# Attention-pooled user history scored by a batch-normalised three-layer MLP

A Trainium2 kernel in raw Bass, and a series of changes to it. Each change is traced through the code, then its result is given.

The 512 users are handled as 64 units of two quads. SP loads each unit's history into one of six slots, the PE projects it into `hist_ps`, and DVE masks each quad into one of twenty `kept` slots while summing it. The PE then forms keys, ACT applies the ReLU into `hidden`, and the PE sums the scores of four units at a time into `score_ps`. DVE takes the maximum, ACT the exponent, and GPSIMD (DVE for the last four units) splits the normalised weights into bf16 parts that `spread_attn` broadcasts to `attn_ps` (`key_ps` for late odd units), where `attended_sum` reduces them against `kept`. The MLP runs at the tail in two column ranges, reusing `hist_ps` and `score_ps`; explicit semaphores order the engines and their reuse of buffers.

## The inputs

The reference program's inputs, by name, type and shape:

~~~text
r_candidate_features: float32 [512, 128]
r_history_features: float32 [512, 200, 128]
r_history_length: int32 [512]
L0_rec_Wi: float32 [128, 64]
L0_rec_bi: float32 [64]
L0_rec_Wq: float32 [64, 64]
L0_rec_Wk: float32 [64, 64]
L0_rec_Wv: float32 [64]
L0_rec_W1: float32 [192, 128]
L0_rec_b1: float32 [128]
L0_rec_g1: float32 [128]
L0_rec_be1: float32 [128]
L0_rec_m1: float32 [128]
L0_rec_v1: float32 [128]
L0_rec_W2: float32 [128, 64]
L0_rec_b2: float32 [64]
L0_rec_g2: float32 [64]
L0_rec_be2: float32 [64]
L0_rec_m2: float32 [64]
L0_rec_v2: float32 [64]
L0_rec_W3: float32 [64, 32]
L0_rec_b3: float32 [32]
L0_rec_g3: float32 [32]
L0_rec_be3: float32 [32]
L0_rec_m3: float32 [32]
L0_rec_v3: float32 [32]
L0_rec_Wo: float32 [32, 1]
L0_rec_bo: float32 [1]
~~~

## The kernel

This version passes the check below.

~~~python
from contextlib import ExitStack
import concourse.bass as bass
from concourse import mybir
F32 = mybir.dt.float32
BF16 = mybir.dt.bfloat16
I32 = mybir.dt.int32
ALU = mybir.AluOpType
ACT = mybir.ActivationFunctionType
USERS, SEQ, FEAT, EMB = 512, 200, 128, 64
HID1, HID2, HID3 = 128, 64, 32
BN_EPS = 1e-05
MASKED = -1e30
HALF = USERS // 2
QUADS = HALF // 2
QCOLS = 2 * SEQ
UNITS = QUADS // 2
SB_QUADS = 8
SB_UNITS = SB_QUADS // 2
UNIT_PAIRS = 4
SUPERBLOCKS = QUADS // SB_QUADS
LAST = SUPERBLOCKS - 1
LOAD_SLOTS = 6
KEPT_SLOTS = 20
HID_SLOTS = 2 * SB_QUADS
DELAY = 9
SCORE_AT = SB_UNITS + 1
MAX_AT = SCORE_AT + 1
WARMUPS = 8
MORE_WARMUPS = 6
GAP_WARMUPS = 4
TAIL_WARMUPS = 3
COPIES = 3
TILE_ROWS = 8
FREE_AT = UNITS - DELAY
PART_UNITS = UNITS - 8
MLP_PARTS = (slice(0, UNIT_PAIRS * PART_UNITS), slice(UNIT_PAIRS * PART_UNITS, HALF))
PARAM_COLS = {}
_at = 0
for _name, _width in (("wi", EMB), ("wiT", FEAT), ("wk2", 2 * EMB), ("wq2", 2 * EMB), ("bi", 1), ("wv", 1),
                      ("keep1", 1), ("keep2", 1), ("row", 1), ("w1", 3 * HID1), ("w2", HID2), ("w3", HID3), ("wo", 1),
                      ("bo", 1), ("b", 3), ("g", 3), ("be", 3), ("m", 3), ("v", 3)):
    PARAM_COLS[_name] = (_at, _width)
    _at += _width
PARAMS = _at
EARLY = PARAM_COLS["w1"][0]
def build(nc, hist_dram, cand_dram, params_dram, lens_dram, out_dram):
    with ExitStack() as ctx:
        def sb(name, shape, dt=F32):
            return ctx.enter_context(nc.sbuf_tensor(name, shape, dt))
        def psum(name, shape):
            return ctx.enter_context(nc.psum_tensor(name, shape, F32))
        def sem(name):
            return ctx.enter_context(nc.semaphore(name))
        params = sb("params", [128, PARAMS])
        def param(name, rows=slice(0, 128)):
            at, width = PARAM_COLS[name]
            return params[rows, at:at + width]
        def key_weights(h):
            at = PARAM_COLS["wk2"][0]
            return params[64 * h:64 * h + 64, at:at + EMB]
        history = sb("history", [128, LOAD_SLOTS, 2, 4, SEQ])
        candT = sb("candT", [128, 2, QUADS, 2])
        row_item = sb("row_item", [128, 2 * TILE_ROWS, EMB])
        warmup = sb("warmup", [128, QCOLS], BF16)
        lens_raw = sb("lens_raw", [128, HALF + SUPERBLOCKS], I32)
        lens = sb("lens", [128, HALF + SUPERBLOCKS])
        pair_len = lens[:, 0:HALF]
        row_len = lens[:, HALF:HALF + SUPERBLOCKS]
        folded = sb("folded", [128, EMB])
        wv_rows = sb("wv_rows", [128, 2, 4, 32])
        cand = sb("cand", [128, HALF])
        query_bias = sb("query_bias", [128, 1])
        query = sb("query", [128, HALF])
        item = sb("item", [128, SEQ])
        spread = sb("spread", [128, 2 * TILE_ROWS, EMB], BF16)
        hidden = sb("hidden", [128, HID_SLOTS, 2, SEQ])
        kept = sb("kept", [128, KEPT_SLOTS, 2, SEQ])
        scratch = sb("scratch", [128, 2, 2, SEQ])
        mask_bias = sb("mask_bias", [128, 2, SEQ])
        scores = sb("scores", [128, 2, SEQ])
        neg_max = sb("neg_max", [128, 2])
        weights = sb("weights", [128, 2, SEQ])
        weight_sum = sb("weight_sum", [128, 2])
        inv_sum = sb("inv_sum", [128, 2])
        part_a = sb("part_a", [128, SEQ], BF16)
        part_b = sb("part_b", [128, SEQ], BF16)
        attn = sb("attn", [128, SEQ])
        rest = sb("rest", [128, SEQ])
        parts = sb("parts", [128, 2, SEQ], BF16)
        hist_sum = sb("hist_sum", [128, HALF])
        attended = sb("attended", [128, HALF])
        interest = sb("interest", [128, HALF])
        average = sb("average", [128, HALF])
        inv_len = sb("inv_len", [128, HALF])
        count = sb("count", [128, HALF])
        bn_scale = sb("bn_scale", [128, 3])
        bn_shift = sb("bn_shift", [128, 3])
        bn_power = sb("bn_power", [128, 3])
        x1 = sb("x1", [HID1, 2, HALF])
        x2 = sb("x2", [HID2, 2, HALF])
        x3 = sb("x3", [HID3, 2, HALF])
        table_loader = sb("table_loader", [1, 1])
        result = sb("result", [1, 2, HALF])
        hist_ps = psum("hist_ps", [128, 2, 512])
        key_ps = psum("key_ps", [128, 2, 512])
        score_ps = psum("score_ps", [128, 2, 512])
        attn_ps = psum("attn_ps", [128, 2, 512])
        w1 = param("w1").rearrange("p (c n) -> p c n", c=3)
        z1 = hist_ps[:, :, 0:HALF]
        z2, z3, z4 = (score_ps[0:n, bank, :].rearrange("p (h n) -> p h n", h=2)
                      for n, bank in ((HID2, 0), (HID3, 0), (1, 1)))
        def attn_banks(unit):
            return key_ps if unit >= FREE_AT and unit % 2 == 1 else attn_ps
        def key_banks(unit):
            return hist_ps if unit == UNITS - 1 else key_ps
        warmup_cleared = sem("warmup_cleared")
        early_landed = sem("early_landed")
        late_landed = sem("late_landed")
        cand_landed = sem("cand_landed")
        lens_landed = sem("lens_landed")
        batch_landed = [sem(f"batch_landed{i}") for i in range(LOAD_SLOTS)]
        first_quad_landed = sem("first_quad_landed")
        item_made = sem("item_made")
        row_item_made = sem("row_item_made")
        spread_made = sem("spread_made")
        wv_steps = sem("wv_steps")
        wv_ready = sem("wv_ready")
        lens_ready = sem("lens_ready")
        folded_product = sem("folded_product")
        folded_ready = sem("folded_ready")
        bias_product = sem("bias_product")
        bias_ready = sem("bias_ready")
        query_product = sem("query_product")
        query_ready = sem("query_ready")
        cand_product = sem("cand_product")
        cand_ready = sem("cand_ready")
        hist_ready = sem("hist_ready")
        masked_summed = sem("masked_summed")
        key_ready = sem("key_ready")
        relu_done = sem("relu_done")
        scored = sem("scored")
        mask_ready = sem("mask_ready")
        max_ready = sem("max_ready")
        exp_done = sem("exp_done")
        inv_ready = sem("inv_ready")
        split_steps = sem("split_steps")
        parts_ready = sem("parts_ready")
        attn_spread = sem("attn_spread")
        attn_summed = sem("attn_summed")
        bn_steps = sem("bn_steps")
        bn_ready = sem("bn_ready")
        count_ready = sem("count_ready")
        inv_len_ready = sem("inv_len_ready")
        mean_steps = sem("mean_steps")
        average_ready = sem("average_ready")
        interest_ready = sem("interest_ready")
        z1_ready = sem("z1_ready")
        x1_ready = sem("x1_ready")
        z2_ready = sem("z2_ready")
        x2_ready = sem("x2_ready")
        z3_ready = sem("z3_ready")
        x3_ready = sem("x3_ready")
        z4_ready = sem("z4_ready")
        result_ready = sem("result_ready")
        result_stored = sem("result_stored")
        block = ctx.enter_context(nc.Block())
        def wait(eng, semaphore, value):
            if value > 0:
                eng.wait_ge(semaphore, value)
        @block.sync
        def _(sp):
            def load(unit):
                wait(sp, hist_ready, 2 * (unit - LOAD_SLOTS + 1))
                slot = unit % LOAD_SLOTS
                sp.dma_start(history[:, slot, :, :, :].rearrange("f h p s -> f (h p s)"),
                             hist_dram[unit, :, :]).then_inc(batch_landed[slot], 16)
            hist_quads = hist_dram[0, :, :].rearrange("f (h p s) -> f h p s", h=2, p=4)
            sp.dma_start(history[:, 0, :, 0:2, :], hist_quads[:, :, 0:2, :]).then_inc(first_quad_landed, 16)
            sp.dma_start(history[:, 0, :, 2:4, :], hist_quads[:, :, 2:4, :]).then_inc(batch_landed[0], 16)
            sp.dma_start(candT[:, :, :, :].rearrange("f h g v -> f (h g v)"), cand_dram).then_inc(cand_landed, 16)
            for unit in range(1, UNITS):
                load(unit)
                if unit == LOAD_SLOTS - 1:
                    sp.dma_start(params[:, EARLY:PARAMS], params_dram[:, EARLY:PARAMS]).then_inc(late_landed, 16)
            sp.wait_ge(result_ready, 2)
            sp.dma_start(out_dram.rearrange("(a n) -> a n", a=1), result[:, :, :].rearrange("a h n -> a (h n)")).then_inc(result_stored, 16)
            sp.wait_ge(result_stored, 16)
        @block.gpsimd
        def _(pool):
            pool.iota(item[:, :], pattern=[[1, SEQ]], base=0, channel_multiplier=0,
                      allow_small_or_imprecise_dtypes=True).then_inc(item_made, 1)
            pool.iota(row_item[:, :, :], pattern=[[1, 2 * TILE_ROWS], [0, EMB]], base=0, channel_multiplier=0,
                      allow_small_or_imprecise_dtypes=True).then_inc(row_item_made, 1)
            pool.memset(wv_rows[:, :, :, :], 0.0).then_inc(wv_steps, 1)
            pool.wait_ge(wv_steps, 1)
            for v in range(2):
                wv_view = wv_rows[:, v, :, :].rearrange("p k (c n) -> p k c n", n=TILE_ROWS)
                for j in range(2):
                    rows = wv_view[64 * j:64 * j + 64, :, 0:COPIES, :]
                    pool.affine_select(out=rows, in_=rows, compare_op=ALU.not_equal, fill=1.0, base=j ^ v,
                                       pattern=[[2, 4], [0, COPIES], [-1, TILE_ROWS]],
                                       channel_multiplier=0).then_inc(wv_steps, 1)
            pool.wait_ge(wv_steps, 5)
            pool.wait_ge(early_landed, 16)
            pool.tensor_scalar(wv_rows[:, :, :, :], wv_rows[:, :, :, :], param("wv"), 1.0, ALU.mult, ALU.mult).then_inc(wv_ready, 1)
            pool.wait_ge(row_item_made, 1)
            pool.tensor_scalar(spread[:, :, :], row_item[:, :, :], param("row"), 1.0,
                               ALU.is_equal, ALU.mult).then_inc(spread_made, 1)
            def mask(j):
                wait(pool, max_ready, j - 1)
                pool.tensor_scalar(mask_bias[:, j % 2, :], item[:, :], row_len[:, j:j + 1], MASKED,
                                   ALU.is_ge, ALU.mult).then_inc(mask_ready, 1)
            def split(j):
                bank = j % 2
                done = 4 * j
                pool.wait_ge(inv_ready, j + 1)
                wait(pool, parts_ready, j)
                pool.tensor_scalar(attn[:, :], weights[:, bank, :], inv_sum[:, bank:bank + 1], 1.0,
                                   ALU.mult, ALU.mult).then_inc(split_steps, 1)
                pool.tensor_scalar(part_a[:, :], weights[:, bank, :], inv_sum[:, bank:bank + 1], param("keep1"),
                                   ALU.mult, ALU.mult).then_inc(split_steps, 1)
                pool.wait_ge(split_steps, done + 2)
                pool.tensor_tensor(rest[:, :], attn[:, :], part_a[:, :], ALU.subtract).then_inc(split_steps, 1)
                pool.wait_ge(split_steps, done + 3)
                pool.tensor_scalar(part_b[:, :], rest[:, :], param("keep2"), 1.0,
                                   ALU.mult, ALU.mult).then_inc(split_steps, 1)
                pool.wait_ge(split_steps, done + 4)
                wait(pool, attn_spread, SB_UNITS * (j - 1))
                pool.tensor_tensor(parts[:, bank, :], rest[:, :], part_b[:, :], ALU.subtract).then_inc(parts_ready, 1)
            pool.wait_ge(lens_ready, 1)
            mask(0)
            mask(1)
            pool.tensor_scalar(count[:, :], pair_len, float(SEQ), 0.0, ALU.min, ALU.max).then_inc(count_ready, 1)
            pool.wait_ge(late_landed, 16)
            pool.memset(bn_power[:, :], -0.5).then_inc(bn_steps, 1)
            pool.tensor_scalar(bn_scale[:, :], param("v"), BN_EPS, None, ALU.add).then_inc(bn_steps, 1)
            pool.tensor_tensor(bn_shift[:, :], param("b"), param("m"), ALU.subtract).then_inc(bn_steps, 1)
            pool.wait_ge(bn_steps, 3)
            pool.tensor_tensor(bn_scale[:, :], bn_scale[:, :], bn_power[:, :], ALU.pow).then_inc(bn_steps, 1)
            pool.wait_ge(bn_steps, 4)
            pool.tensor_tensor(bn_scale[:, :], bn_scale[:, :], param("g"), ALU.mult).then_inc(bn_steps, 1)
            pool.wait_ge(bn_steps, 5)
            pool.tensor_tensor(bn_shift[:, :], bn_shift[:, :], bn_scale[:, :], ALU.mult).then_inc(bn_steps, 1)
            pool.wait_ge(bn_steps, 6)
            pool.tensor_tensor(bn_shift[:, :], bn_shift[:, :], param("be"), ALU.add).then_inc(bn_ready, 1)
            for j in range(LAST):
                split(j)
                if j + 2 <= LAST:
                    mask(j + 2)
        @block.scalar
        def _(act):
            def relu(unit):
                act.wait_ge(key_ready, unit + 1)
                wait(act, scored, unit // SB_UNITS - 1)
                banks = key_banks(unit)
                for at in range(2):
                    g = 2 * unit + at
                    for v in range(2):
                        act.activation(hidden[:, g % HID_SLOTS, v, :], banks[:, v, at * SEQ:(at + 1) * SEQ], ACT.Relu,
                                       bias=query[:, 2 * g + v:2 * g + v + 1]).then_inc(relu_done, 1)
            def exponent(j):
                bank = j % 2
                act.wait_ge(max_ready, j + 1)
                wait(act, parts_ready, j - 1)
                act.activation(weights[:, bank, :], scores[:, bank, :], ACT.Exp, bias=neg_max[:, bank:bank + 1], scale=-1.0,
                               accum_out=weight_sum[:, bank:bank + 1]).then_inc(exp_done, 1)
            def mlp_stage(n, stage):
                pairs = MLP_PARTS[n]
                if stage == 1:
                    act.wait_ge(bn_ready, 1)
                    act.wait_ge(z1_ready, n + 1)
                    act.activation(x1[:, :, pairs], z1[:, :, pairs], ACT.Relu, bias=bn_shift[:, 0:1],
                                   scale=bn_scale[:, 0:1]).then_inc(x1_ready, 1)
                if stage == 2:
                    act.wait_ge(z2_ready, n + 1)
                    act.activation(x2[:, :, pairs], z2[:, :, pairs], ACT.Relu, bias=bn_shift[0:HID2, 1:2],
                                   scale=bn_scale[0:HID2, 1:2]).then_inc(x2_ready, 1)
                if stage == 3:
                    act.wait_ge(z3_ready, n + 1)
                    act.activation(x3[:, :, pairs], z3[:, :, pairs], ACT.Relu, bias=bn_shift[0:HID3, 2:3],
                                   scale=bn_scale[0:HID3, 2:3]).then_inc(x3_ready, 1)
                if stage == 4:
                    act.wait_ge(z4_ready, n + 1)
                    act.activation(result[:, :, pairs], z4[:, :, pairs], ACT.Sigmoid,
                                   bias=param("bo", slice(0, 1))).then_inc(result_ready, 1)
            act.dma_start(params[:, 0:EARLY], params_dram[:, 0:EARLY]).then_inc(early_landed, 16)
            act.dma_start(lens_raw[:, :], lens_dram).then_inc(lens_landed, 16)
            act.wait_ge(bias_product, 1)
            act.activation(query_bias[:, :], attn_ps[:, 1, 0:1], ACT.Copy).then_inc(bias_ready, 1)
            act.wait_ge(query_product, 1)
            act.wait_ge(bias_ready, 1)
            act.activation(query[:, :], attn_ps[:, 0, 0:HALF], ACT.Identity, bias=query_bias[:, 0:1]).then_inc(query_ready, 1)
            act.wait_ge(cand_product, 1)
            act.activation(cand[:, :], score_ps[:, 0, 0:HALF], ACT.Identity, bias=param("bi")).then_inc(cand_ready, 1)
            act.wait_ge(query_ready, 1)
            for unit in range(UNITS):
                j, at = divmod(unit + 1 - MAX_AT, SB_UNITS)
                relu(unit)
                if at == 0 and j >= 0:
                    exponent(j)
            exponent(LAST)
            act.activation(table_loader[:, :], param("bo", slice(0, 1)), ACT.Sigmoid)
            for stage in range(1, 4):
                mlp_stage(0, stage)
            mlp_stage(1, 1)
            mlp_stage(1, 2)
            mlp_stage(0, 4)
            mlp_stage(1, 3)
            mlp_stage(1, 4)
        @block.tensor
        def _(pe):
            def keep_busy(bank=1):
                pe.matmul(score_ps[:, bank, 0:QCOLS], warmup[:, 0:128], warmup[:, :], start=True, stop=True)
            def queries():
                for name in ("wk2", "wq2"):
                    product = pe.matmul(attn_ps[:, 1, 0:1], param(name, slice(0, EMB)), param("bi", slice(0, EMB)),
                                        start=(name == "wk2"), stop=(name == "wq2"))
                product.then_inc(bias_product, 1)
                pe.wait_ge(cand_landed, 16)
                pe.wait_ge(folded_ready, 1)
                by_column = attn_ps[:, 0, 0:HALF].rearrange("p (g v) -> p g v", v=2)
                for v in range(2):
                    for j in range(2):
                        product = pe.matmul(by_column[64 * j:64 * j + 64, :, v], folded[:, :], candT[:, j ^ v, :, v],
                                            start=True, stop=True)
                product.then_inc(query_product, 1)
                for h in range(2):
                    product = pe.matmul(score_ps[64 * h:64 * h + 64, 0, 0:HALF], param("wi"),
                                        candT[:, h, :, :].rearrange("f g v -> f (g v)"), start=True, stop=True)
                product.then_inc(cand_product, 1)
            def project(g):
                unit, at = divmod(g, 2)
                slot = unit % LOAD_SLOTS
                if g == 0:
                    pe.wait_ge(first_quad_landed, 16)
                elif at == 0 or g == 1:
                    pe.wait_ge(batch_landed[slot], 16 * (unit // LOAD_SLOTS + 1))
                wait(pe, masked_summed, 2 * (g - 1))
                for h in range(2):
                    product = pe.matmul(hist_ps[64 * h:64 * h + 64, g % 2, 0:QCOLS], param("wi"),
                                        history[:, slot, h, 2 * at:2 * at + 2, :].rearrange("f p s -> f (p s)"),
                                        start=True, stop=True)
                product.then_inc(hist_ready, 1)
            def keys(unit):
                first = 2 * unit % KEPT_SLOTS
                pe.wait_ge(masked_summed, 4 * (unit + 1))
                if unit < UNITS - 1:
                    wait(pe, relu_done, 4 * unit)
                banks = key_banks(unit)
                for j in range(2):
                    for h in range(2):
                        product = pe.matmul(banks[64 * j:64 * j + 64, h ^ j, 0:QCOLS], key_weights(h),
                                            kept[64 * h:64 * h + 64, first:first + 2, h ^ j, :], start=True, stop=True)
                product.then_inc(key_ready, 1)
            def score(j):
                pe.wait_ge(relu_done, 2 * SB_QUADS * (j + 1))
                wait(pe, max_ready, j - 1)
                for k in range(4):
                    for c in range(4):
                        quad = (SB_QUADS * j + 2 * k + c // 2) % HID_SLOTS
                        product = pe.matmul(score_ps[32 * c:32 * c + 32, j % 2, 0:SEQ], wv_rows[:, c % 2, k, :],
                                            hidden[:, quad, c % 2, :], start=(k == 0), stop=(k == 3))
                product.then_inc(scored, 1)
            def spread_attn(unit):
                j, k = divmod(unit, SB_UNITS)
                if k == 0:
                    pe.wait_ge(parts_ready, j + 1)
                if unit == FREE_AT:
                    pe.wait_ge(relu_done, 4 * (UNITS - 1))
                else:
                    wait(pe, attn_summed, UNIT_PAIRS * (unit - 1 if unit > FREE_AT else unit))
                banks = attn_banks(unit)
                for v in range(2):
                    for at in range(2):
                        rows = slice(64 * at, 64 * at + 64)
                        for h in range(2):
                            product = pe.matmul(banks[64 * h:64 * h + 64, at, v * SEQ:(v + 1) * SEQ],
                                                spread[rows, TILE_ROWS * v + 2 * k + h, :], parts[rows, j % 2, :],
                                                start=True, stop=True)
                product.then_inc(attn_spread, 1)
            def mlp_stage(n, stage):
                pairs = MLP_PARTS[n]
                if stage == 0:
                    pe.wait_ge(late_landed, 16)
                    pe.wait_ge(average_ready, n + 1)
                    for c, x in ((1, cand), (2, average)):
                        for h in range(2):
                            rows = slice(64 * h, 64 * h + 64)
                            pe.matmul(z1[:, h, pairs], w1[rows, c, :], x[rows, pairs],
                                      start=(c == 1), stop=False, skip_group_check=True)
                if stage == 1:
                    pe.wait_ge(interest_ready, n + 1)
                    for h in range(2):
                        rows = slice(64 * h, 64 * h + 64)
                        product = pe.matmul(z1[:, h, pairs], w1[rows, 0, :], interest[rows, pairs],
                                            start=False, stop=True, skip_group_check=True)
                    product.then_inc(z1_ready, 1)
                if stage == 2:
                    pe.wait_ge(x1_ready, n + 1)
                    pe.matmul(z2[:, :, pairs], param("w2"), x1[:, :, pairs], start=True, stop=True).then_inc(z2_ready, 1)
                if stage == 3:
                    pe.wait_ge(x2_ready, n + 1)
                    pe.matmul(z3[:, :, pairs], param("w3", slice(0, HID2)), x2[:, :, pairs],
                              start=True, stop=True).then_inc(z3_ready, 1)
                if stage == 4:
                    pe.wait_ge(max_ready, SUPERBLOCKS)
                    pe.wait_ge(x3_ready, n + 1)
                    pe.matmul(z4[:, :, pairs], param("wo", slice(0, HID3)), x3[:, :, pairs],
                              start=True, stop=True).then_inc(z4_ready, 1)
            pe.wait_ge(warmup_cleared, 1)
            for _ in range(WARMUPS):
                keep_busy()
            pe.wait_ge(early_landed, 16)
            pe.matmul(attn_ps[:, 0, 0:EMB], param("wiT", slice(0, EMB)), param("wq2", slice(0, EMB))[:, 0:EMB],
                      start=True, stop=True).then_inc(folded_product, 1)
            for _ in range(MORE_WARMUPS):
                keep_busy()
            for unit in range(UNITS):
                project(2 * unit)
                if unit == 0:
                    for _ in range(GAP_WARMUPS):
                        keep_busy()
                project(2 * unit + 1)
                if unit == 0:
                    queries()
                j, at = divmod(unit - SCORE_AT, SB_UNITS)
                if at == 0 and j >= 0:
                    if j == 0:
                        pe.wait_ge(wv_ready, 1)
                        pe.wait_ge(cand_ready, 1)
                    score(j)
                if unit >= 1:
                    keys(unit - 1)
                if unit >= DELAY:
                    if unit == DELAY:
                        pe.wait_ge(spread_made, 1)
                        pe.wait_ge(query_ready, 1)
                    spread_attn(unit - DELAY)
            first = UNITS - DELAY
            keys(UNITS - 1)
            spread_attn(first)
            spread_attn(first + 1)
            spread_attn(first + 2)
            pe.wait_ge(max_ready, LAST)
            for _ in range(TAIL_WARMUPS):
                keep_busy((LAST + 1) % 2)
            score(LAST)
            spread_attn(first + 3)
            spread_attn(first + 4)
            mlp_stage(0, 0)
            mlp_stage(0, 1)
            spread_attn(first + 5)
            spread_attn(first + 6)
            mlp_stage(0, 2)
            spread_attn(first + 7)
            mlp_stage(0, 3)
            spread_attn(first + 8)
            mlp_stage(1, 0)
            mlp_stage(0, 4)
            for stage in range(1, 5):
                mlp_stage(1, stage)
        @block.vector
        def _(dve):
            def masked_sum(g):
                dve.wait_ge(hist_ready, g + 1)
                wait(dve, attn_summed, 2 * (g - KEPT_SLOTS + 1))
                for u in range(2):
                    col = 2 * g + u
                    dve.scalar_tensor_tensor(out=kept[:, g % KEPT_SLOTS, u, :], in0=item[:, :], scalar=pair_len[:, col:col + 1],
                                             in1=hist_ps[:, g % 2, u * SEQ:(u + 1) * SEQ], op0=ALU.is_lt, op1=ALU.mult,
                                             accum_out=hist_sum[:, col:col + 1]).then_inc(masked_summed, 1)
            def attended_sum(unit, pairs=range(UNIT_PAIRS)):
                dve.wait_ge(attn_spread, unit + 1)
                banks = attn_banks(unit)
                for c in pairs:
                    at, v = divmod(c, 2)
                    q = 2 * unit + at
                    col = UNIT_PAIRS * unit + c
                    wait(dve, attn_summed, col - 3)
                    dve.tensor_tensor_reduce(scratch[:, at, v, :], banks[:, at, v * SEQ:(v + 1) * SEQ], kept[:, q % KEPT_SLOTS, v, :],
                                             1.0, 0.0, ALU.mult, ALU.add, attended[:, col:col + 1]).then_inc(attn_summed, 1)
            def maximum(j):
                bank = j % 2
                dve.wait_ge(scored, j + 1)
                dve.wait_ge(mask_ready, j + 1)
                wait(dve, exp_done, j - 1)
                dve.tensor_tensor_reduce(scores[:, bank, :], score_ps[:, bank, 0:SEQ], mask_bias[:, bank, :], -1.0, 3e38,
                                         ALU.add, ALU.min, neg_max[:, bank:bank + 1]).then_inc(max_ready, 1)
            def invert(j):
                bank = j % 2
                dve.wait_ge(exp_done, j + 1)
                dve.reciprocal(inv_sum[:, bank:bank + 1], weight_sum[:, bank:bank + 1]).then_inc(inv_ready, 1)
            def mean(n):
                pairs = MLP_PARTS[n]
                dve.wait_ge(masked_summed, pairs.stop)
                dve.scalar_tensor_tensor(out=average[:, pairs], in0=count[:, pairs], scalar=param("bi"),
                                         in1=hist_sum[:, pairs], op0=ALU.mult, op1=ALU.add).then_inc(mean_steps, 1)
                dve.wait_ge(mean_steps, 1 + n)
                dve.tensor_tensor(average[:, pairs], average[:, pairs], inv_len[:, pairs],
                                  ALU.mult).then_inc(average_ready, 1)
            def store_interest(n):
                pairs = MLP_PARTS[n]
                dve.wait_ge(attn_summed, pairs.stop)
                dve.tensor_scalar(interest[:, pairs], attended[:, pairs], param("bi"), None,
                                  ALU.add).then_inc(interest_ready, 1)
            dve.memset(warmup[:, :], 0.0).then_inc(warmup_cleared, 1)
            dve.wait_ge(folded_product, 1)
            dve.tensor_copy(folded[:, :], attn_ps[:, 0, 0:EMB]).then_inc(folded_ready, 1)
            dve.wait_ge(lens_landed, 16)
            dve.tensor_copy(lens[:, :], lens_raw[:, :]).then_inc(lens_ready, 1)
            dve.wait_ge(lens_ready, 1)
            dve.wait_ge(item_made, 1)
            for unit in range(UNITS):
                masked_sum(2 * unit)
                j, at = divmod(unit - MAX_AT - 1, SB_UNITS)
                if at == 0 and j >= 0:
                    invert(j)
                masked_sum(2 * unit + 1)
                j, at = divmod(unit - MAX_AT, SB_UNITS)
                if at == 0 and j >= 0:
                    maximum(j)
                if unit >= DELAY:
                    attended_sum(unit - DELAY)
                if unit == 3:
                    dve.reciprocal(inv_len[:, :], pair_len).then_inc(inv_len_ready, 1)
                if unit == PART_UNITS + 2:
                    dve.wait_ge(early_landed, 16)
                    dve.wait_ge(count_ready, 1)
                    dve.wait_ge(inv_len_ready, 1)
                    mean(0)
            first = UNITS - DELAY
            attended_sum(first)
            attended_sum(first + 1)
            store_interest(0)
            mean(1)
            attended_sum(first + 2)
            maximum(LAST)
            attended_sum(first + 3)
            invert(LAST)
            bank = LAST % 2
            inverse = inv_sum[:, bank:bank + 1]
            done = 4 * LAST
            dve.wait_ge(parts_ready, LAST)
            dve.wait_ge(inv_ready, LAST + 1)
            dve.tensor_scalar(attn[:, :], weights[:, bank, :], inverse, None, ALU.mult).then_inc(split_steps, 1)
            dve.tensor_scalar(part_a[:, :], weights[:, bank, :], inverse, param("keep1"),
                              ALU.mult, ALU.mult).then_inc(split_steps, 1)
            attended_sum(first + 4, (0,))
            dve.wait_ge(split_steps, done + 2)
            dve.tensor_tensor(rest[:, :], attn[:, :], part_a[:, :], ALU.subtract).then_inc(split_steps, 1)
            attended_sum(first + 4, (1,))
            dve.wait_ge(split_steps, done + 3)
            dve.tensor_scalar(part_b[:, :], rest[:, :], param("keep2"), None, ALU.mult).then_inc(split_steps, 1)
            attended_sum(first + 4, (2,))
            dve.wait_ge(split_steps, done + 4)
            dve.wait_ge(attn_spread, SB_UNITS * (LAST - 1))
            dve.tensor_tensor(parts[:, bank, :], rest[:, :], part_b[:, :], ALU.subtract).then_inc(parts_ready, 1)
            attended_sum(first + 4, (3,))
            for unit in range(first + 5, UNITS):
                attended_sum(unit)
            store_interest(1)
def kernel(**inputs):
    import numpy as np
    import concourse.bacc as bacc
    from concourse.bass_utils import run_bass_kernel_spmd
    take = {name: np.ascontiguousarray(value) for name, value in inputs.items()}
    hist = take["r_history_features"].reshape(2, UNITS, 4, SEQ, FEAT).transpose(1, 4, 0, 2, 3)
    hist = np.ascontiguousarray(hist).reshape(UNITS, FEAT, 2 * 4 * SEQ)
    cand = take["r_candidate_features"].reshape(2, QUADS, 2, FEAT).transpose(3, 0, 1, 2)
    cand = np.ascontiguousarray(cand).reshape(FEAT, USERS)
    length = take["r_history_length"]
    lens = np.zeros((128, HALF + SUPERBLOCKS), length.dtype)
    lens[0:64, 0:HALF] = length[0:HALF]
    lens[64:128, 0:HALF] = length[HALF:USERS]
    rows = length.reshape(2, SUPERBLOCKS, SB_UNITS, 2, 2).transpose(3, 4, 2, 0, 1).reshape(4, TILE_ROWS, SUPERBLOCKS)
    row_view = lens[:, HALF:].reshape(4, 32, SUPERBLOCKS)
    for copy in range(COPIES):
        row_view[:, TILE_ROWS * copy:TILE_ROWS * (copy + 1)] = rows
    lens[:, HALF:] = row_view.reshape(128, SUPERBLOCKS)
    params = np.zeros((128, PARAMS), np.float32)
    def put(name, value, column=0, halves=1):
        at = PARAM_COLS[name][0] + column
        value = value.reshape(value.shape[0], -1)
        n, width = value.shape
        for h in range(halves):
            params[64 * h:64 * h + n, at:at + width] = value
    put("wi", take["L0_rec_Wi"])
    put("wiT", take["L0_rec_Wi"].T)
    for name, source in (("wk2", "Wk"), ("wq2", "Wq")):
        for copy in range(2):
            put(name, take[f"L0_rec_{source}"], copy * EMB, halves=2)
    for name, source in (("bi", "bi"), ("wv", "Wv")):
        put(name, take[f"L0_rec_{source}"], halves=2)
    row_copy = np.arange(128) % 32 // TILE_ROWS
    put("keep1", (row_copy >= 1).astype(np.float32))
    put("keep2", (row_copy >= 2).astype(np.float32))
    put("row", np.where(row_copy < COPIES, np.arange(128) // 32 % 2 * TILE_ROWS + np.arange(128) % TILE_ROWS, -1).astype(np.float32))
    for c in range(3):
        put("w1", take["L0_rec_W1"][EMB * c:EMB * (c + 1)], c * HID1, halves=2)
    put("w2", take["L0_rec_W2"])
    put("w3", take["L0_rec_W3"])
    put("wo", take["L0_rec_Wo"])
    put("bo", take["L0_rec_bo"])
    for layer in range(3):
        for name in ("b", "g", "be", "m", "v"):
            put(name, take[f"L0_rec_{name}{layer + 1}"], layer)
    nc = bacc.Bacc("TRN2", target_bir_lowering=False, num_devices=1)
    arrays = {"history_dram": hist, "candidates_dram": cand, "parameters_dram": params, "lengths_dram": lens}
    aps = [nc.dram_tensor(name, a.shape, mybir.dt.from_np(a.dtype), kind="ExternalInput").ap()
           for name, a in arrays.items()]
    out = nc.dram_tensor("probability", (USERS,), F32, kind="ExternalOutput").ap()
    build(nc, *aps, out)
    return run_bass_kernel_spmd(nc, [arrays], core_ids=[0]).results[0]["probability"]
~~~

## The check

Each version is built for the chip and then run in the instruction-level simulator with its race detector on. The run must end, and the outputs must be finite and agree with the reference within bounds. A version can fail by a data race (a PSUM bank conflict among them), a semaphore race, a deadlock, NaN or inf, wrong values, a read of memory that it has not written, or a refusal by the build. The simulator fills memory that was never written with NaN and refuses most reads of bytes that still belong to an earlier tile.

## Change 1, to the kernel above

~~~diff
--- before.py
+++ after.py
@@ -32,6 +32,7 @@
 COPIES = 3
 TILE_ROWS = 8
 FREE_AT = UNITS - DELAY
+HELPED = (UNITS - 8, UNITS - 4, UNITS - 2)
 PART_UNITS = UNITS - 8
 MLP_PARTS = (slice(0, UNIT_PAIRS * PART_UNITS), slice(UNIT_PAIRS * PART_UNITS, HALF))
 PARAM_COLS = {}
@@ -89,6 +90,9 @@
         parts = sb("parts", [128, 2, SEQ], BF16)
         hist_sum = sb("hist_sum", [128, HALF])
         attended = sb("attended", [128, HALF])
+        help_attn = sb("help_attn", [128, 2, SEQ])
+        help_product = sb("help_product", [128, 2, SEQ])
+        help_out = sb("help_out", [128, SEQ])
         interest = sb("interest", [128, HALF])
         average = sb("average", [128, HALF])
         inv_len = sb("inv_len", [128, HALF])
@@ -147,6 +151,9 @@
         parts_ready = sem("parts_ready")
         attn_spread = sem("attn_spread")
         attn_summed = sem("attn_summed")
+        help_copied = sem("help_copied")
+        help_multiplied = sem("help_multiplied")
+        help_summed = sem("help_summed")
         bn_steps = sem("bn_steps")
         bn_ready = sem("bn_ready")
         count_ready = sem("count_ready")
@@ -164,6 +171,10 @@
         result_ready = sem("result_ready")
         result_stored = sem("result_stored")
         block = ctx.enter_context(nc.Block())
+        def helped_before(unit):
+            return sum(u < unit for u in HELPED)
+        def sums_before(unit):
+            return UNIT_PAIRS * unit - 2 * helped_before(unit)
         def wait(eng, semaphore, value):
             if value > 0:
                 eng.wait_ge(semaphore, value)
@@ -247,6 +258,11 @@
                 split(j)
                 if j + 2 <= LAST:
                     mask(j + 2)
+            for n, unit in enumerate(HELPED):
+                pool.wait_ge(help_copied, n + 1)
+                wait(pool, help_summed, 2 * n)
+                pool.tensor_tensor(help_product[:, :, :], help_attn[:, :, :], kept[:, (2 * unit + 1) % KEPT_SLOTS, :, :],
+                                   ALU.mult).then_inc(help_multiplied, 1)
         @block.scalar
         def _(act):
             def relu(unit):
@@ -285,6 +301,18 @@
                                    bias=param("bo", slice(0, 1))).then_inc(result_ready, 1)
             act.dma_start(params[:, 0:EARLY], params_dram[:, 0:EARLY]).then_inc(early_landed, 16)
             act.dma_start(lens_raw[:, :], lens_dram).then_inc(lens_landed, 16)
+            def help_copy(n):
+                unit = HELPED[n]
+                act.wait_ge(attn_spread, unit + 1)
+                wait(act, help_multiplied, n)
+                act.activation(help_attn[:, :, :].rearrange("p v s -> p (v s)"), attn_banks(unit)[:, 1, 0:QCOLS],
+                               ACT.Copy).then_inc(help_copied, 1)
+            def help_sum(n):
+                act.wait_ge(help_multiplied, n + 1)
+                for v in range(2):
+                    col = UNIT_PAIRS * HELPED[n] + 2 + v
+                    act.activation(help_out[:, :], help_product[:, v, :], ACT.Copy,
+                                   accum_out=attended[:, col:col + 1]).then_inc(help_summed, 1)
             act.wait_ge(bias_product, 1)
             act.activation(query_bias[:, :], attn_ps[:, 1, 0:1], ACT.Copy).then_inc(bias_ready, 1)
             act.wait_ge(query_product, 1)
@@ -298,10 +326,17 @@
                 relu(unit)
                 if at == 0 and j >= 0:
                     exponent(j)
+            help_copy(0)
+            help_sum(0)
             exponent(LAST)
             act.activation(table_loader[:, :], param("bo", slice(0, 1)), ACT.Sigmoid)
-            for stage in range(1, 4):
-                mlp_stage(0, stage)
+            mlp_stage(0, 1)
+            help_copy(1)
+            mlp_stage(0, 2)
+            help_sum(1)
+            help_copy(2)
+            mlp_stage(0, 3)
+            help_sum(2)
             mlp_stage(1, 1)
             mlp_stage(1, 2)
             mlp_stage(0, 4)
@@ -368,7 +403,9 @@
                 if unit == FREE_AT:
                     pe.wait_ge(relu_done, 4 * (UNITS - 1))
                 else:
-                    wait(pe, attn_summed, UNIT_PAIRS * (unit - 1 if unit > FREE_AT else unit))
+                    last = unit - 2 if unit > FREE_AT else unit - 1
+                    wait(pe, attn_summed, sums_before(last + 1))
+                    wait(pe, help_copied, helped_before(last + 1))
                 banks = attn_banks(unit)
                 for v in range(2):
                     for at in range(2):
@@ -470,13 +507,16 @@
                                              in1=hist_ps[:, g % 2, u * SEQ:(u + 1) * SEQ], op0=ALU.is_lt, op1=ALU.mult,
                                              accum_out=hist_sum[:, col:col + 1]).then_inc(masked_summed, 1)
             def attended_sum(unit, pairs=range(UNIT_PAIRS)):
+                if unit in HELPED:
+                    pairs = range(2)
                 dve.wait_ge(attn_spread, unit + 1)
                 banks = attn_banks(unit)
                 for c in pairs:
                     at, v = divmod(c, 2)
                     q = 2 * unit + at
                     col = UNIT_PAIRS * unit + c
-                    wait(dve, attn_summed, col - 3)
+                    if unit > 0:
+                        dve.wait_ge(attn_summed, sums_before(unit - 1) + (c + 1 if c < 2 or unit - 1 not in HELPED else 0))
                     dve.tensor_tensor_reduce(scratch[:, at, v, :], banks[:, at, v * SEQ:(v + 1) * SEQ], kept[:, q % KEPT_SLOTS, v, :],
                                              1.0, 0.0, ALU.mult, ALU.add, attended[:, col:col + 1]).then_inc(attn_summed, 1)
             def maximum(j):
@@ -500,7 +540,8 @@
                                   ALU.mult).then_inc(average_ready, 1)
             def store_interest(n):
                 pairs = MLP_PARTS[n]
-                dve.wait_ge(attn_summed, pairs.stop)
+                dve.wait_ge(attn_summed, sums_before(pairs.stop // UNIT_PAIRS))
+                wait(dve, help_summed, 2 * helped_before(pairs.stop // UNIT_PAIRS))
                 dve.tensor_scalar(interest[:, pairs], attended[:, pairs], param("bi"), None,
                                   ALU.add).then_inc(interest_ready, 1)
             dve.memset(warmup[:, :], 0.0).then_inc(warmup_cleared, 1)
~~~

For three late units, the last two pair sums move off the vector engine: the scalar engine copies `attn_banks`, the GPSIMD engine multiplies by `kept`, and the scalar engine accumulates into `attended` through `help_out`. Two things are to be checked: whether every wait derived from `sums_before` and `helped_before` matches the increments issued, and whether successive writes of `help_out` in `help_sum` are ordered by a semaphore.

With `UNITS` at 64, `HELPED` is (56, 60, 62). A helped unit increments `attn_summed` twice instead of four times, and `sums_before` subtracts two per helped unit: 224 before unit 56, 226 before unit 57, 250 in all. `spread_attn(58)` reuses `attn_ps` after unit 56 and waits for 226 sums and one `help_copied`. `store_interest(1)` waits for 250 sums and six `help_summed`, and `help_sum` issues two for each of three units. The counts agree.

`help_out` is a single row of `SEQ` columns. In `help_sum(0)` the only wait, on `help_multiplied`, stands ahead of the loop. The `v = 0` activation writes `help_out[:, :]` and puts its sum in column 226; `v = 1` writes the same 200 columns and sums into 227. The first increments `help_summed`, but ACT never waits on it. The Trainium skill ("ScalarE: Activation LUTs") states that back-to-back ACTIVATEs overlap, so queue order does not complete the first write.

The two writes race. No line reads `help_out`, so a chip's results would be unharmed; only the detector's rule is broken.

Verdict: it fails with a data race.

Result: the version failed with a data race.

~~~text
RaceCondition: Single-core race (core 0)
WRITE(help_out) without proper synchronization with prior op WRITE(help_out) which is Activation instruction #278, but this WRITE is only synchronized with Activation instructions through #277.
Prior Instruction I-851 : ACT Activation wait:S[help_multiplied]>=1 out=[dt.float32@help_out_set:[[200, 128], [1, 200]], dt.float32@attended_set+226:[[256, 128], [1, 1]]] in=[dt.float32@help_product_set:[[400, 128], [1, 200]], 0, 1, 0] func=ActivationFunctionType.Copy  update:S[help_summed]++1
Current Instruction I-852 : ACT Activation out=[dt.float32@help_out_set:[[200, 128], [1, 200]], dt.float32@attended_set+227:[[256, 128], [1, 1]]] in=[dt.float32@help_product_set+200:[[400, 128], [1, 200]], 0, 1, 0] func=ActivationFunctionType.Copy  update:S[help_summed]++1
~~~

## Change 2, to the kernel above

~~~diff
--- before.py
+++ after.py
@@ -32,6 +32,7 @@
 COPIES = 3
 TILE_ROWS = 8
 FREE_AT = UNITS - DELAY
+HELPED = (UNITS - 8, UNITS - 4, UNITS - 2)
 PART_UNITS = UNITS - 8
 MLP_PARTS = (slice(0, UNIT_PAIRS * PART_UNITS), slice(UNIT_PAIRS * PART_UNITS, HALF))
 PARAM_COLS = {}
@@ -89,6 +90,9 @@
         parts = sb("parts", [128, 2, SEQ], BF16)
         hist_sum = sb("hist_sum", [128, HALF])
         attended = sb("attended", [128, HALF])
+        help_attn = sb("help_attn", [128, 2, SEQ])
+        help_product = sb("help_product", [128, 2, SEQ])
+        help_out = sb("help_out", [128, 2, SEQ])
         interest = sb("interest", [128, HALF])
         average = sb("average", [128, HALF])
         inv_len = sb("inv_len", [128, HALF])
@@ -147,6 +151,9 @@
         parts_ready = sem("parts_ready")
         attn_spread = sem("attn_spread")
         attn_summed = sem("attn_summed")
+        help_copied = sem("help_copied")
+        help_multiplied = sem("help_multiplied")
+        help_summed = sem("help_summed")
         bn_steps = sem("bn_steps")
         bn_ready = sem("bn_ready")
         count_ready = sem("count_ready")
@@ -164,6 +171,10 @@
         result_ready = sem("result_ready")
         result_stored = sem("result_stored")
         block = ctx.enter_context(nc.Block())
+        def helped_before(unit):
+            return sum(u < unit for u in HELPED)
+        def sums_before(unit):
+            return UNIT_PAIRS * unit - 2 * helped_before(unit)
         def wait(eng, semaphore, value):
             if value > 0:
                 eng.wait_ge(semaphore, value)
@@ -247,6 +258,11 @@
                 split(j)
                 if j + 2 <= LAST:
                     mask(j + 2)
+            for n, unit in enumerate(HELPED):
+                pool.wait_ge(help_copied, n + 1)
+                wait(pool, help_summed, 2 * n)
+                pool.tensor_tensor(help_product[:, :, :], help_attn[:, :, :], kept[:, (2 * unit + 1) % KEPT_SLOTS, :, :],
+                                   ALU.mult).then_inc(help_multiplied, 1)
         @block.scalar
         def _(act):
             def relu(unit):
@@ -285,6 +301,18 @@
                                    bias=param("bo", slice(0, 1))).then_inc(result_ready, 1)
             act.dma_start(params[:, 0:EARLY], params_dram[:, 0:EARLY]).then_inc(early_landed, 16)
             act.dma_start(lens_raw[:, :], lens_dram).then_inc(lens_landed, 16)
+            def help_copy(n):
+                unit = HELPED[n]
+                act.wait_ge(attn_spread, unit + 1)
+                wait(act, help_multiplied, n)
+                act.activation(help_attn[:, :, :].rearrange("p v s -> p (v s)"), attn_banks(unit)[:, 1, 0:QCOLS],
+                               ACT.Copy).then_inc(help_copied, 1)
+            def help_sum(n):
+                act.wait_ge(help_multiplied, n + 1)
+                for v in range(2):
+                    col = UNIT_PAIRS * HELPED[n] + 2 + v
+                    act.activation(help_out[:, v, :], help_product[:, v, :], ACT.Copy,
+                                   accum_out=attended[:, col:col + 1]).then_inc(help_summed, 1)
             act.wait_ge(bias_product, 1)
             act.activation(query_bias[:, :], attn_ps[:, 1, 0:1], ACT.Copy).then_inc(bias_ready, 1)
             act.wait_ge(query_product, 1)
@@ -298,10 +326,17 @@
                 relu(unit)
                 if at == 0 and j >= 0:
                     exponent(j)
+            help_copy(0)
+            help_sum(0)
             exponent(LAST)
             act.activation(table_loader[:, :], param("bo", slice(0, 1)), ACT.Sigmoid)
-            for stage in range(1, 4):
-                mlp_stage(0, stage)
+            mlp_stage(0, 1)
+            help_copy(1)
+            mlp_stage(0, 2)
+            help_sum(1)
+            help_copy(2)
+            mlp_stage(0, 3)
+            help_sum(2)
             mlp_stage(1, 1)
             mlp_stage(1, 2)
             mlp_stage(0, 4)
@@ -368,7 +403,9 @@
                 if unit == FREE_AT:
                     pe.wait_ge(relu_done, 4 * (UNITS - 1))
                 else:
-                    wait(pe, attn_summed, UNIT_PAIRS * (unit - 1 if unit > FREE_AT else unit))
+                    last = unit - 2 if unit > FREE_AT else unit - 1
+                    wait(pe, attn_summed, sums_before(last + 1))
+                    wait(pe, help_copied, helped_before(last + 1))
                 banks = attn_banks(unit)
                 for v in range(2):
                     for at in range(2):
@@ -470,13 +507,16 @@
                                              in1=hist_ps[:, g % 2, u * SEQ:(u + 1) * SEQ], op0=ALU.is_lt, op1=ALU.mult,
                                              accum_out=hist_sum[:, col:col + 1]).then_inc(masked_summed, 1)
             def attended_sum(unit, pairs=range(UNIT_PAIRS)):
+                if unit in HELPED:
+                    pairs = range(2)
                 dve.wait_ge(attn_spread, unit + 1)
                 banks = attn_banks(unit)
                 for c in pairs:
                     at, v = divmod(c, 2)
                     q = 2 * unit + at
                     col = UNIT_PAIRS * unit + c
-                    wait(dve, attn_summed, col - 3)
+                    if unit > 0:
+                        dve.wait_ge(attn_summed, sums_before(unit - 1) + (c + 1 if c < 2 or unit - 1 not in HELPED else 0))
                     dve.tensor_tensor_reduce(scratch[:, at, v, :], banks[:, at, v * SEQ:(v + 1) * SEQ], kept[:, q % KEPT_SLOTS, v, :],
                                              1.0, 0.0, ALU.mult, ALU.add, attended[:, col:col + 1]).then_inc(attn_summed, 1)
             def maximum(j):
@@ -500,7 +540,8 @@
                                   ALU.mult).then_inc(average_ready, 1)
             def store_interest(n):
                 pairs = MLP_PARTS[n]
-                dve.wait_ge(attn_summed, pairs.stop)
+                dve.wait_ge(attn_summed, sums_before(pairs.stop // UNIT_PAIRS))
+                wait(dve, help_summed, 2 * helped_before(pairs.stop // UNIT_PAIRS))
                 dve.tensor_scalar(interest[:, pairs], attended[:, pairs], param("bi"), None,
                                   ALU.add).then_inc(interest_ready, 1)
             dve.memset(warmup[:, :], 0.0).then_inc(warmup_cleared, 1)
~~~

Three late units have their last two pair sums computed by a scalar copy, a GPSIMD product and a scalar accumulation into `attended`, with `help_out` holding one row per `v`. Two things are to be checked: whether all reuse of `help_attn`, `help_product` and `help_out` is ordered by semaphores, and whether the counts from `sums_before` and `helped_before` guard `scratch` and the `attn_banks` reused by `spread_attn`.

`help_copy(n)` overwrites `help_attn` only once `help_multiplied` reaches n, so the product that read the previous copy has finished. Each product waits for `help_copied` of n+1 before reading, and for `help_summed` of 2n, both sums of the previous unit, before overwriting `help_product`. `help_sum(n)` waits for `help_multiplied` of n+1, and that product had itself waited for 2n sums, so the previous writes of `help_out` are complete. Within one call, `v = 0` and `v = 1` write different rows.

Units 56, 60 and 62 each give two increments of `attn_summed`, as `sums_before` counts. Pair 0 of unit 57 waits for 225, which covers unit 56's write of that `scratch` row; pair 2 waits for 224, which covers unit 55's, since unit 56 writes none.

Helped units are even, so all use `attn_ps`: DVE reads bank index 0 and ACT index 1. `spread_attn(58)` waits for 226 sums and one `help_copied`, so both readers are done before the PE writes. `store_interest(1)` waits for 250 sums and six `help_summed`, so every column is written.

Verdict: it passes the check.

Result: the version passed the check.

## Change 3, on top of change 2

~~~diff
--- before.py
+++ after.py
@@ -508,7 +508,7 @@
                                              accum_out=hist_sum[:, col:col + 1]).then_inc(masked_summed, 1)
             def attended_sum(unit, pairs=range(UNIT_PAIRS)):
                 if unit in HELPED:
-                    pairs = range(2)
+                    pairs = [c for c in pairs if c < UNIT_PAIRS - 1]
                 dve.wait_ge(attn_spread, unit + 1)
                 banks = attn_banks(unit)
                 for c in pairs:
~~~

In `attended_sum`, the pairs kept for a unit in `HELPED` become the requested ones below `UNIT_PAIRS - 1` instead of the fixed first two. Two things are to be checked: whether the increments of `attn_summed` agree with the counts that `sums_before` gives to every waiter, and whether each column of `attended` in a helped unit has a single writer among `attended_sum` and `help_sum`.

For units 56, 60 and 62 the filter keeps pairs 0, 1 and 2, so each issues three increments of `attn_summed` while `sums_before` counts two. After unit 56 the count is 227 and `sums_before(57)` is 226, so `spread_attn(58)` can be released one sum early. Pair 2 of unit 56 writes `attended` column 226, and `help_sum(0)` with `v = 0` writes 226 too, with no wait between them. Neither place holds.

A PSUM read breaks first. Pair 2 has `at` = 1, so DVE reads `attn_ps[:, 1, 0:200]`. On ACT, `help_copy(0)` reads `attn_banks(unit)[:, 1, 0:QCOLS]`, the same bank and partitions. Both wait for `attn_spread` of 57; DVE adds only `attn_summed` of 220 + 3 = 223 and never waits for `help_copied`. The Trainium skill ("PSUM — Partial Sum Buffer") states that two engines' simultaneous reads of one bank and quadrant collide and mostly return wrong data.

The other two faults lie behind that copy: `help_sum(0)` follows it through `help_multiplied`, and `spread_attn(58)` waits for `help_copied`.

Verdict: it fails with a data race.

Result: the version failed with a data race.

~~~text
PsumBankConflict: PSUM bank conflict (core 0): DVE READ(attn_ps) and the earlier Activation READ(attn_ps) both use PSUM bank 7, partitions 0-31, and nothing orders them: the earlier instruction is Activation instruction #277 and engine DVE is only synchronized with Activation instructions through #272. Two engines may not access one 2048-byte PSUM bank within the same 32-partition quadrant at the same time, reads included and whether or not their bytes overlap (here partitions 0-127 on Activation and 0-127 on DVE): the bank is one single-ported RAM per partition and the hardware does not arbitrate. On trn2 the NEFF runs to completion and NRT reports TRAINIUM_NC_ERROR_TYPE_PSUM_COLLISION (NRT_EXEC_COMPLETED_WITH_ERR, code 1004), a colliding read can return corrupted data and a colliding Activation or DVE write is mostly dropped; measured for every pairing of a PE write, an Activation read or write and a DVE read or write in one block, clean across quadrants and across banks. Order the two with a semaphore wait, or put them on different banks. (neuron-cc's scheduler fences such pairs, in a pass concourse does not run; Tile serializes the accesses to each PSUM bank.)
[cut]
~~~
